# Vector-engine ordering around the variance and root step of the grouped layer norm in part three

A Trainium2 kernel in raw Bass, reviewed for correctness before it was run.

## The reference

~~~python
import numpy as np
import jax
import jax.numpy as jnp
def _softmax(x, axis=-1):
    return jax.nn.softmax(x, axis=axis)
def _gelu(x):
    return jax.nn.gelu(x, approximate=True)
def _silu(x):
    return jax.nn.silu(x)
def _sigmoid(x):
    return jax.nn.sigmoid(x)
def _layernorm(x, axis=-1, eps=1e-05):
    m = jnp.mean(x, axis=axis, keepdims=True)
    v = jnp.var(x, axis=axis, keepdims=True)
    return (x - m) / jnp.sqrt(v + eps)
def _scatter_add(tgt, idx, src, axis=0):
    return tgt.at[idx].add(src)
def _segment_sum(src, seg, n):
    return jax.ops.segment_sum(src, seg, n)
kernel_name = 'mk_adj_resnorm_d2_adj_r2_b460ab'
def setup_inputs(seed: int=0):
    np.random.seed(seed)
    _w = jnp.asarray
    def _rec_inputs():
        import jax
        import jax.numpy as jnp
        _gk = jax.random.key(seed)
        x = -0.0002928 + 1 * jax.random.normal(jax.random.fold_in(_gk, 1), (8, 1024, 128), jnp.float32)
        _a = jax.random.bernoulli(jax.random.fold_in(_gk, 2), 0.00195312, (8, 1024, 1024))
        _a = jnp.logical_or(_a, jnp.swapaxes(_a, -1, -2))
        _a = jnp.logical_or(_a, jnp.eye(1024, dtype=bool))
        _af = _a.astype(jnp.float32)
        _af = _af * jax.random.uniform(jax.random.fold_in(_gk, 3), (8, 1024, 1024), jnp.float32, 0.05, 1)
        adj = _af
        return (x, adj)
    x, adj = _rec_inputs()
    def _L0_gnn_setup():
        import jax, jax.numpy as jnp
        import numpy as np
        EPS = 1e-05
        N_LAYERS_TOTAL = 4
        key = jax.random.key(seed)
        ks = jax.random.split(key, 6)
        B, N, C = (16, 1024, 128)
        x = jax.random.normal(ks[0], (B, N, C), dtype=jnp.float32)
        adj = jax.random.uniform(ks[1], (B, N, N), dtype=jnp.float32)
        W = jax.random.normal(ks[2], (N_LAYERS_TOTAL, C, C), dtype=jnp.float32) * (1.0 / np.sqrt(C))
        b = jnp.zeros((N_LAYERS_TOTAL, C), dtype=jnp.float32)
        gamma = jnp.ones((N_LAYERS_TOTAL, C), dtype=jnp.float32)
        beta = jnp.zeros((N_LAYERS_TOTAL, C), dtype=jnp.float32)
        return {'x': x, 'adj': adj, 'W': W, 'b': b, 'gamma': gamma, 'beta': beta}
    _L0_gnn_all = _L0_gnn_setup()
    _L0_gnn_in = {k: v for k, v in _L0_gnn_all.items() if k in ('W', 'b', 'gamma', 'beta')}
    del _L0_gnn_all
    def _L1_gnn_setup():
        import jax, jax.numpy as jnp
        import numpy as np
        B, T, IN_CH, OUT_CH = (4, 256, 128, 128)
        NEG_INF = -1e+22
        key = jax.random.key(seed)
        kx, ka, kq, kk, kp = jax.random.split(key, 5)
        x = jax.random.normal(kx, (B, T, IN_CH), dtype=jnp.float32)
        adj = jax.random.normal(ka, (B, T, T), dtype=jnp.float32)
        s_qk = float(np.sqrt(6.0 / (IN_CH + OUT_CH)))
        WQ = jax.random.uniform(kq, (IN_CH, OUT_CH), jnp.float32, -s_qk, s_qk)
        WK = jax.random.uniform(kk, (IN_CH, OUT_CH), jnp.float32, -s_qk, s_qk)
        s_p = float(np.sqrt(6.0 / (OUT_CH + 1)))
        p = jax.random.uniform(kp, (OUT_CH,), jnp.float32, -s_p, s_p)
        return {'x': x, 'adj': adj, 'WQ': WQ, 'WK': WK, 'p': p}
    _L1_gnn_all = _L1_gnn_setup()
    _L1_gnn_in = {k: v for k, v in _L1_gnn_all.items() if k in ('WQ', 'WK', 'p')}
    del _L1_gnn_all
    return {'x': x, 'adj': adj, 'L0_gnn_W': _L0_gnn_in['W'], 'L0_gnn_b': _L0_gnn_in['b'], 'L0_gnn_gamma': _L0_gnn_in['gamma'], 'L0_gnn_beta': _L0_gnn_in['beta'], 'L1_gnn_WQ': _L1_gnn_in['WQ'], 'L1_gnn_WK': _L1_gnn_in['WK'], 'L1_gnn_p': _L1_gnn_in['p']}
def reference(x, adj, L0_gnn_W, L0_gnn_b, L0_gnn_gamma, L0_gnn_beta, L1_gnn_WQ, L1_gnn_WK, L1_gnn_p):
    import jax
    import jax.numpy as jnp
    def _L0_gnn_ref(x, adj, W, b, gamma, beta):
        import jax, jax.numpy as jnp
        import numpy as np
        EPS = 1e-05
        N_LAYERS_TOTAL = 4
        h = x
        for i in range(N_LAYERS_TOTAL):
            h = jnp.einsum('bnm,bmc->bnc', adj, h @ W[i]) + b[i]
            h = jax.nn.relu(h)
            mu = jnp.mean(h, axis=(0, 1))
            var = jnp.mean(jnp.square(h - mu), axis=(0, 1))
            h = gamma[i] * (h - mu) * jax.lax.rsqrt(var + EPS) + beta[i]
        return h
    def _L1_gnn_ref(x, adj, WQ, WK, p):
        import jax, jax.numpy as jnp
        import numpy as np
        B, T, IN_CH, OUT_CH = (4, 256, 128, 128)
        NEG_INF = -1e+22
        mask = jnp.where(adj > 0, jnp.float32(0.0), jnp.float32(NEG_INF))
        q = x @ WQ
        k = x @ WK
        h = jax.nn.relu(q[:, None, :, :] + k[:, :, None, :])
        score = jnp.einsum('bijd,d->bij', h, p)
        att = jax.nn.softmax(score + mask, axis=-1)
        return jnp.matmul(att, x)
    x = _layernorm(x + _L0_gnn_ref(x, adj, L0_gnn_W, L0_gnn_b, L0_gnn_gamma, L0_gnn_beta), axis=-1)
    x = _layernorm(x + _L1_gnn_ref(x, adj, L1_gnn_WQ, L1_gnn_WK, L1_gnn_p), axis=-1)
    return x
_drawn_inputs = setup_inputs
def setup_inputs(seed=0):
    import zlib
    import numpy as np
    out = dict(_drawn_inputs(seed))
    spreads = {'L0_gnn_b': (0.0, 0.1), 'L0_gnn_gamma': (1.0, 0.2), 'L0_gnn_beta': (0.0, 0.1)}
    factors = {}
    for name, (base, spread) in spreads.items():
        noise = np.random.default_rng([zlib.crc32(name.encode()), seed]).standard_normal(out[name].shape)
        drawn = base * np.exp(spread * noise) if base else spread * noise
        out[name] = jnp.asarray(drawn.astype(out[name].dtype))
    for name, factor in factors.items():
        out[name] = (out[name] * factor).astype(out[name].dtype)
    return out
~~~

## The kernel before

This version passed the check below.

Parts that the change does not touch are left out, as marked.

~~~python
from contextlib import ExitStack
import numpy as np
import concourse.bass as bass
from concourse import mybir
from concourse.alu_op_type import AluOpType as ALU
ACT = mybir.ActivationFunctionType
AX = mybir.AxisListType
f32, f16, i32 = mybir.dt.float32, mybir.dt.float16, mybir.dt.int32
ds = bass.ds
P = 128
B, N, C = 8, 1024, 128
LAYERS = 4
MT = N // P
NODES = B * N
TILES = NODES // P
HALF = N // 2
QH = MT // 2
CHUNKS = 2 * B
RES = 3
STREAM = B - RES
UNIT = MT * HALF
SUB = UNIT // 2
RING = 4
GROUPS = TILES // RING
QUAD = 4
K = 24
ROUNDS = K // 8
EPS = 1e-5
NEG = -1e22
LIST, OWN, CNT, SELF, ROW = 3 * C, 3 * C + K, 3 * C + K + 1, 3 * C + K + 2, 3 * C + K + 4
INFO = ROW - LIST
# ... lines 32 to 39 left out
def part_one(nc, ctx, io, mem):
    sem = lambda name: ctx.enter_context(nc.semaphore(name))
# ... lines 42 to 78 left out
    NORM_STEPS = 6
# ... lines 80 to 393 left out
def rank_nodes(nc, dve, mem, sums, rank, ext_done, diag_in, cls_ready, cls_full):
# ... lines 395 to 401 left out
    S = E[:, INFO * TILES:(INFO + K) * TILES]
# ... lines 403 to 460 left out
def constants(nc, ctx, mem):
    made = ctx.enter_context(nc.semaphore("made"))
# ... lines 463 to 488 left out
def part_two(nc, ctx, io, mem):
    sem = lambda name: ctx.enter_context(nc.semaphore(name))
# ... lines 491 to 493 left out
    A = mem["A"]
# ... lines 495 to 698 left out
def part_three(nc, ctx, io, mem):
    sem = lambda name: ctx.enter_context(nc.semaphore(name))
    A = mem["A"]
# ... lines 702 to 706 left out
    R = range(RING)
    G = [carve((K + QUAD - 1) * 2 * C) for _ in R]
# ... lines 709 to 719 left out
    veps, std, rstd = carve(RING), carve(RING), carve(RING)
    assert at[0] <= 2 * (RES + 1) * UNIT
    D = [mem["hT"][:, u * (K + 1) * P:(u + 1) * (K + 1) * P] for u in range(2)]
    acc = mem["bank"]
    plan = mem["plan"][0:1, :].rearrange("p (g w) -> p g w", w=2 * RING)
    p_in = sem("p_in")
    mine_in = [sem(f"mine_in{v}") for v in range(2 * RING)]
    slot_in = [sem(f"slot_in{r}") for r in R]
    tile_done = sem("tile_done")
    out_ready = sem("out_ready")
    out_done = [sem(f"out_done{r}") for r in R]
    step = sem("step")
    masked_ready = sem("masked_ready")
    wgt_set = sem("wgt_set")
    diag_ready = sem("diag_ready")
    acc_ready = sem("acc_ready")
    var3 = sem("var3")
    std3 = sem("std3")
    fin = sem("fin")
    pool_on3 = sem("pool_on3")
    block = ctx.enter_context(nc.Block())
    def slots_of(eng, g):
        return load_values(nc, eng, plan[:, ds(g, 1), 0:RING], 1, K)
    def for_slots(eng, n, body):
        body(0)
        for s in range(1, 4):
            with eng.If(n > s):
                body(s)
        with eng.If(n > 4):
            body(4)
            for s in range(5, 8):
                with eng.If(n > s):
                    body(s)
            with eng.If(n > 8):
                body(8)
                for s in range(9, K):
                    with eng.If(n > s):
                        body(s)
                eng.nop()
            eng.nop()
    @block.sync
    def _(sp):
        full = sp.value_load(mem["full"][0:1, 0:1], min_val=0, max_val=NODES)
        with sp.If(full < 1):
            sp.dma_start(minus_p, io["p"].rearrange("(o c) -> o c", o=1).to_broadcast([P, C])).then_inc(p_in, 16)
            def load(i, v, first):
                if not first:
                    sp.wait_ge(tile_done, 2 * RING * (i - 1) + v + 1)
                sp.dma_start(mine[v], io["sorted"][ds((2 * RING * i + v) * P, P), :]).then_inc(mine_in[v], 16)
            for v in range(2 * RING):
                load(0, v, True)
            with sp.Fori(1, GROUPS // 2) as i:
                for v in range(2 * RING):
                    load(i, v, False)
    @block.gpsimd
    def _(pool):
        full = pool.value_load(mem["full"][0:1, 0:1], min_val=0, max_val=NODES)
        with pool.If(full < 1):
            def gathers(i, half, r, n, first):
                if not first:
                    hold(pool, acc_ready, RING * (2 * i + half - 1) + r + 1, pool_on3)
                v = RING * half + r
                hold(pool, mine_in[v], 16 * (i + 1), pool_on3)
                lists = mine[v][:, LIST:LIST + K].bitcast(i32)
                def slot(s):
                    pool.indirect_dma_start(G[r][:, s * 2 * C:(s + 1) * 2 * C], None, io["qx"],
                                            bass.IndirectOffsetOnAxis(ap=lists[:, s:s + 1], axis=0)).then_inc(slot_in[r], 16)
                for_slots(pool, n, slot)
            def scatter(g, half, r):
                hold(pool, out_ready, RING * g + r + 1, pool_on3)
                pool.indirect_dma_start(io["out"], bass.IndirectOffsetOnAxis(ap=home[half][:, r:r + 1].bitcast(i32), axis=0), o[r], None).then_inc(out_done[r], 16)
            def group(i, half, scatters):
                n = slots_of(pool, 2 * i + half)
                for r in R:
                    gathers(i, half, r, n[r], isinstance(i, int) and i + half == 0)
                    if r == 0 and scatters:
                        for k in R:
                            scatter(2 * i + half - 2, half, k)
            for half in range(2):
                group(0, half, False)
            with pool.Fori(1, GROUPS // 2) as i:
                for half in range(2):
                    group(i, half, True)
            for r in R:
                scatter(GROUPS - 2, 0, r)
            for r in R:
                scatter(GROUPS - 1, 1, r)
            for r in R:
                pool.wait_ge(out_done[r], 16 * GROUPS)
    @block.scalar
    def _(act):
        full = act.value_load(mem["full"][0:1, 0:1], min_val=0, max_val=NODES)
        with act.If(full < 1):
            def weights(g, half, r, n, first):
                t, u = RING * g + r, r % 2
                d = den[half][:, r:r + 1]
                act.wait_ge(masked_ready, t + 1)
                nc.scalar.activation(wgt[u], masked[r], ACT.Exp, bias=least[r], scale=-1.0, accum_out=d).then_inc(wgt_set, 1)
                act.wait_ge(wgt_set, 2 * t + 1)
                nc.scalar.activation(own_wgt[u], wgt[u][:, K:K + 1], ACT.Identity, bias=d).then_inc(wgt_set, 1)
                if not first:
                    act.wait_ge(acc_ready, t - 1)
                def diag(s):
                    nc.scalar.activation(D[u][:, s * P:(s + 1) * P], mem["ident"][:, :], ACT.Copy, scale=wgt[u][:, s:s + 1])
                for_slots(act, n, diag)
                act.wait_ge(wgt_set, 2 * t + 2)
                nc.scalar.activation(D[u][:, K * P:(K + 1) * P], mem["ident"][:, :], ACT.Copy, scale=own_wgt[u]).then_inc(diag_ready, 1)
            def group(g, half, first):
                n = slots_of(act, g)
                for r in R:
                    weights(g, half, r, n[r], first and r < 2)
                    if r == 1 and not first:
                        root(g - 1)
            def root(g):
                act.wait_ge(var3, g + 1)
                nc.scalar.activation(std, veps, ACT.Sqrt).then_inc(std3, 1)
            group(0, 0, True)
            group(1, 1, False)
            with act.Fori(1, GROUPS // 2) as i:
                for half in range(2):
                    group(2 * i + half, half, False)
            root(GROUPS - 1)
    @block.tensor
    def _(pe):
        full = pe.value_load(mem["full"][0:1, 0:1], min_val=0, max_val=NODES)
        with pe.If(full < 1):
            def tile_sum(g, half, r, n):
                t, u = RING * g + r, r % 2
                out = acc[RING * half + r][:, 0:C]
                pe.wait_ge(diag_ready, t + 1)
                def slot(s):
                    nc.tensor.matmul(out, D[u][:, s * P:(s + 1) * P], G[r][:, s * 2 * C + C:(s + 1) * 2 * C], start=(s == 0), stop=False)
                for_slots(pe, n, slot)
                nc.tensor.matmul(out, D[u][:, K * P:(K + 1) * P], mine[RING * half + r][:, 2 * C:3 * C], start=False, stop=True).then_inc(acc_ready, 1)
            with pe.Fori(0, GROUPS // 2) as i:
                for half in range(2):
                    n = slots_of(pe, 2 * i + half)
                    for r in R:
                        tile_sum(2 * i + half, half, r, n[r])
    @block.vector
    def _(dve):
        full = dve.value_load(mem["full"][0:1, 0:1], min_val=0, max_val=NODES)
        with dve.If(full < 1):
            for u in range(2):
                nc.vector.memset(score[u], 0.0).then_inc(fin, 1)
            n = slots_of(dve, 0)
            for r in R:
                nc.vector.tensor_scalar(G[r][:, ds(n[r] * 2 * C, (QUAD - 1) * 2 * C)], mem["ones"][:, 0:1].to_broadcast([P, (QUAD - 1) * 2 * C]), 0.0, None, ALU.mult).then_inc(fin, 1)
            dve.wait_ge(p_in, 16)
            nc.vector.tensor_scalar(minus_p, minus_p, -1.0, None, ALU.mult).then_inc(fin, 1)
            dve.wait_ge(fin, RING + 3)
            def scores(g, half, r, n, arrive):
                u, v = r % 2, RING * half + r
                dve.sem_clear(step)
                dve.wait_ge(mine_in[v], 8 * (g - half) + 16)
                k = mine[v][:, 0:C]
                k_quad = mine[v][:, 0:C].rearrange("p (o c) -> p o c", o=1).to_broadcast([P, QUAD, C])
                def add_k(j):
                    q = G[r][:, j * QUAD * 2 * C:(j + 1) * QUAD * 2 * C].rearrange("p (s c) -> p s c", s=QUAD)[:, :, 0:C]
                    nc.vector.tensor_tensor(w[j % 2].rearrange("p (s c) -> p s c", s=QUAD), q, k_quad, ALU.add).then_inc(step, 1)
                def dot(row, s):
                    return nc.vector.scalar_tensor_tensor(row, row, 0.0, minus_p, ALU.max, ALU.mult, accum_out=score[u][:, s:s + 1])
                def quad(j):
                    for s in range(QUAD):
                        last = dot(w[j % 2][:, s * C:(s + 1) * C], j * QUAD + s)
                    last.then_inc(step, 1)
                def more(j):
                    with dve.If(n > QUAD * j):
                        add_k(j)
                        dve.wait_ge(step, 2 * j + 2)
                        quad(j)
                        dve.wait_ge(step, 2 * j + 3)
                        if (j + 1) * QUAD < K:
                            more(j + 1)
                        dve.nop()
                nc.vector.tensor_tensor(w_self, mine[v][:, C:2 * C], k, ALU.add).then_inc(step, 1)
                nc.vector.tensor_scalar(mask[u][:, 0:K], mem["slot"][:, :], mine[v][:, CNT:CNT + 1], -NEG, ALU.is_ge, ALU.mult)
                nc.vector.tensor_copy(mask[u][:, K:K + 1], mine[v][:, SELF:SELF + 1])
                dve.wait_ge(step, 1)
                dot(w_self, K)
                dve.wait_ge(slot_in[r], arrive)
                add_k(0)
                dve.wait_ge(step, 2)
                quad(0)
                dve.wait_ge(step, 3)
                more(1)
                dve.sem_clear(step)
                nc.vector.tensor_tensor_reduce(out=masked[r], in0=score[u], in1=mask[u], scale=1.0, scalar=-NEG * 10, op0=ALU.add, op1=ALU.min,
                                               accum_out=least[r]).then_inc(masked_ready, 1)
            def summed(g, half, r):
                t = RING * g + r
                dve.wait_ge(acc_ready, t + 1)
                nc.vector.tensor_copy(home[half][:, r:r + 1], mine[RING * half + r][:, OWN:OWN + 1]).then_inc(tile_done, 1)
                nc.vector.bn_stats(st[:, 6 * r:6 * r + 6], acc[RING * half + r][:, 0:C]).then_inc(step, 1)
                dve.wait_ge(step, 1)
                nc.vector.bn_aggr(mv[:, 2 * r:2 * r + 2], st[:, 6 * r:6 * r + 6])
                if r == RING - 1:
                    nc.vector.scalar_tensor_tensor(veps, den[half], EPS, den[half], ALU.mult, ALU.mult).then_inc(step, 1)
                    dve.wait_ge(step, 2)
                    nc.vector.tensor_tensor(veps, mv[:, 1:2 * RING:2], veps, ALU.add).then_inc(var3, 1)
                    dve.wait_ge(var3, g + 1)
            def finish(g, half, first):
                dve.wait_ge(std3, g + 1)
                nc.vector.reciprocal(rstd, std).then_inc(fin, 1)
                dve.wait_ge(fin, g + RING + 4)
                for r in R:
                    if not first:
                        dve.wait_ge(out_done[r], 16 * g)
                    nc.vector.tensor_scalar(o[r], acc[RING * half + r][:, 0:C], mv[:, 2 * r:2 * r + 1], rstd[:, r:r + 1], ALU.subtract, ALU.mult).then_inc(out_ready, 1)
            def group(g, half, stage):
                v = load_values(nc, dve, plan[:, ds(g, 1), :], 1, 16 * K * GROUPS)
                for r in R:
                    scores(g, half, r, v[r], v[RING + r])
                    if r < 2:
                        if stage > 0:
                            summed(g - 1, 1 - half, RING - 2 + r)
                    else:
                        if r == 2 and stage > 0:
                            finish(g - 1, 1 - half, stage == 1)
                        summed(g, half, r - 2)
            group(0, 0, 0)
            group(1, 1, 1)
            with dve.Fori(1, GROUPS // 2) as i:
                for half in range(2):
                    group(2 * i + half, half, 2)
            for r in (RING - 2, RING - 1):
                dve.sem_clear(step)
                summed(GROUPS - 1, 1, r)
            finish(GROUPS - 1, 1, False)
def part_four(nc, ctx, io, mem):
    sem = lambda name: ctx.enter_context(nc.semaphore(name))
    A, bank = mem["A"], mem["bank"]
    at = [0]
    def carve(cols):
        a = at[0]
        at[0] += cols
        return A[:, a:a + cols]
    qrow, xrow, qT, xT, kT = (carve(N) for _ in range(5))
    wk = carve(C)
    H, kcol = [carve(N) for _ in range(2)], [carve(1) for _ in range(2)]
    adj, mask, scT, masked, att, attT = (carve(N) for _ in range(6))
    pcol, nmax, den, rden, veps, std, rstd = (carve(1) for _ in range(7))
    st, mv, y, o = carve(6), carve(2), carve(C), carve(C)
    tb, sb_, ab, yb = bank[0:2], bank[2:4], bank[4:6], bank[6]
    d_in = sem("d_in")
    d_adj = sem("d_adj")
    d_out = sem("d_out")
    d_rowT = sem("d_rowT")
    d_colT = sem("d_colT")
    d_k = sem("d_k")
    d_h = sem("d_h")
    d_s = sem("d_s")
    d_sT = sem("d_sT")
    d_sc = sem("d_sc")
    d_m = sem("d_m")
    d_mx = sem("d_mx")
    d_e = sem("d_e")
    d_eT = sem("d_eT")
    d_w = sem("d_w")
    d_y = sem("d_y")
    d_v = sem("d_v")
    d_r = sem("d_r")
    d_o = sem("d_o")
    block = ctx.enter_context(nc.Block())
    qx = io["qx"][0:NODES, :].rearrange("(b t p) c -> b p t c", b=B, p=P)
    adj4 = io["adj"].rearrange("b (t p) m -> b t p m", p=P)
    dve_on4 = sem("dve_on4")
    @block.sync
    def _(sp):
        full = sp.value_load(mem["full"][0:1, 0:1], min_val=0, max_val=NODES)
        with sp.If(full > 0):
            with nc.allow_non_contiguous_dma(reason="one column"):
                sp.dma_start(pcol, io["p"].rearrange("(c o) -> c o", o=1)).then_inc(d_in, 16)
            sp.dma_start(wk, io["WK"]).then_inc(d_in, 16)
            def graph(b, first):
                if not first:
                    sp.wait_ge(d_o, MT * b)
                for dst, c in ((qrow, 0), (xrow, C)):
                    sp.dma_start(dst.rearrange("p (t c) -> p t c", c=C), qx[ds(b, 1), :, :, c:c + C].rearrange("o p t c -> p (o t) c")).then_inc(d_in, 16)
                def load(t):
                    sp.dma_start(adj, adj4[ds(b, 1), ds(t, 1)].rearrange("o u p m -> (o u p) m")).then_inc(d_adj, 16)
                def store(t):
                    sp.wait_ge(d_o, MT * b + t + 1)
                    sp.dma_start(io["out"][ds(b * N + t * P, P), :], o).then_inc(d_out, 16)
                load(0)
                with sp.Fori(0, MT - 1) as t:
                    store(t)
                    load(t + 1)
                store(MT - 1)
            graph(0, True)
            with sp.Fori(1, B) as b:
                graph(b, False)
            sp.wait_ge(d_out, 16 * TILES)
    @block.tensor
    def _(pe):
        full = pe.value_load(mem["full"][0:1, 0:1], min_val=0, max_val=NODES)
        with pe.If(full > 0):
            with pe.Fori(0, B) as b:
                pe.wait_ge(d_in, 32 * b + 64)
                for i in range(6):
                    if i >= 2:
                        pe.wait_ge(d_colT, 6 * b + i - 1)
                    if i >= 4:
                        last = nc.tensor.matmul(tb[i % 2][:, :], wk, xT[:, (i - 4) * HALF:(i - 3) * HALF], start=True, stop=True)
                    else:
                        for t in range(QH):
                            m = (i % 2) * QH + t
                            last = nc.tensor.transpose(tb[i % 2][:, t * P:(t + 1) * P], (qrow, xrow)[i // 2][:, m * C:(m + 1) * C], mem["ident"][:, :])
                    last.then_inc(d_rowT, 1)
                with pe.Fori(0, MT) as t:
                    tile = MT * b + t
                    with pe.Fori(0, P // 2) as i:
                        for u in range(2):
                            pe.wait_ge(d_h, P * tile + 2 * i + u + 1)
                            for j in range(MT):
                                last = nc.tensor.matmul(sb_[j // QH][:, ds(2 * i + u + (j % QH) * P, 1)], H[u][:, j * P:(j + 1) * P], pcol, start=True, stop=True)
                            last.then_inc(d_s, 1)
                    for q in range(2):
                        pe.wait_ge(d_sT, 2 * tile + q + 1)
                        for j in range(QH):
                            last = nc.tensor.transpose(tb[q][:, j * P:(j + 1) * P], scT[:, (q * QH + j) * P:(q * QH + j + 1) * P], mem["ident"][:, :])
                        last.then_inc(d_sc, 1)
                    pe.wait_ge(d_e, tile + 1)
                    for q in range(2):
                        for j in range(QH):
                            last = nc.tensor.transpose(ab[q][:, j * P:(j + 1) * P], att[:, (q * QH + j) * P:(q * QH + j + 1) * P], mem["ident"][:, :])
                        last.then_inc(d_eT, 1)
                    for j in range(MT):
                        if j % QH == 0:
                            pe.wait_ge(d_w, 2 * tile + j // QH + 1)
                        last = nc.tensor.matmul(yb[:, 0:C], attT[:, j * P:(j + 1) * P], xrow[:, j * C:(j + 1) * C], start=(j == 0), stop=(j == MT - 1))
                    last.then_inc(d_y, 1)
    @block.scalar
    def _(act):
        full = act.value_load(mem["full"][0:1, 0:1], min_val=0, max_val=NODES)
        with act.If(full > 0):
            with act.Fori(0, B) as b:
                for i in range(6):
                    act.wait_ge(d_rowT, 6 * b + i + 1)
                    nc.scalar.activation((qT, xT, kT)[i // 2][:, (i % 2) * HALF:(i % 2 + 1) * HALF], tb[i % 2][:, :], ACT.Copy).then_inc(d_colT, 1)
                with act.Fori(0, MT) as t:
                    tile = MT * b + t
                    act.wait_ge(d_s, P * (tile + 1))
                    for q in range(2):
                        nc.scalar.activation(scT[:, q * HALF:(q + 1) * HALF], sb_[q][:, :], ACT.Copy).then_inc(d_sT, 1)
                    act.wait_ge(d_mx, tile + 1)
                    nc.scalar.activation(att, masked, ACT.Exp, bias=nmax, accum_out=den).then_inc(d_e, 1)
                    for q in range(2):
                        act.wait_ge(d_eT, 2 * tile + q + 1)
                        nc.scalar.activation(attT[:, q * HALF:(q + 1) * HALF], ab[q][:, :], ACT.Copy).then_inc(d_w, 1)
                    act.wait_ge(d_v, tile + 1)
                    nc.scalar.activation(std, veps, ACT.Sqrt).then_inc(d_r, 1)
    @block.vector
    def _(dve):
        full = dve.value_load(mem["full"][0:1, 0:1], min_val=0, max_val=NODES)
        with dve.If(full > 0):
            def node(tile, t, i, u, first):
                n = P * tile + 2 * i + u
                if not first:
                    dve.wait_ge(d_s, n - 1)
                nc.vector.tensor_copy(kcol[u], kT[:, ds(t * P + 2 * i + u, 1)]).then_inc(d_k, 1)
                dve.wait_ge(d_k, n + 1)
                nc.vector.tensor_scalar(H[u], qT, kcol[u], 0.0, ALU.add, ALU.max).then_inc(d_h, 1)
            def tile_of(b, t, first_out):
                tile = MT * b + t
                dve.sem_clear(d_m)
                def step(ins, n):
                    ins.then_inc(d_m, 1)
                    dve.wait_ge(d_m, n)
                dve.wait_ge(d_adj, 16 * (tile + 1))
                step(nc.vector.tensor_scalar(mask, adj, 0.0, -NEG, ALU.is_gt, ALU.mult), 1)
                for q in range(2):
                    half = slice(q * HALF, (q + 1) * HALF)
                    dve.wait_ge(d_sc, 2 * tile + q + 1)
                    step(nc.vector.scalar_tensor_tensor(masked[:, half], mask[:, half], NEG, tb[q][:, :], ALU.add, ALU.add), 2 + q)
                step(nc.vector.tensor_reduce(nmax, masked, AX.X, ALU.max), 4)
                nc.vector.tensor_scalar(nmax, nmax, -1.0, None, ALU.mult).then_inc(d_mx, 1)
                dve.wait_ge(d_y, tile + 1)
                step(nc.vector.reciprocal(rden, den), 5)
                step(nc.vector.scalar_tensor_tensor(y, yb[:, 0:C], rden, xrow[:, ds(t * C, C)], ALU.mult, ALU.add), 6)
                step(nc.vector.bn_stats(st, y), 7)
                step(nc.vector.bn_aggr(mv, st), 8)
                nc.vector.tensor_scalar(veps, mv[:, 1:2], EPS, None, ALU.add).then_inc(d_v, 1)
                dve.wait_ge(d_r, tile + 1)
                step(nc.vector.reciprocal(rstd, std), 9)
                if not first_out:
                    dve.wait_ge(d_out, 16 * tile)
                nc.vector.tensor_scalar(o, y, mv[:, 0:1], rstd, ALU.subtract, ALU.mult).then_inc(d_o, 1)
            def whole(b, t, first):
                if first:
                    for u in range(2):
                        node(0, 0, 0, u, True)
                    with dve.Fori(1, P // 2) as i:
                        for u in range(2):
                            node(0, 0, i, u, False)
                else:
                    with dve.Fori(0, P // 2) as i:
                        for u in range(2):
                            node(MT * b + t, t, i, u, False)
                tile_of(b, t, first)
            dve.wait_ge(d_colT, 6)
# ... lines 1121 to 1127 left out
def program(nc, io):
    ctx = ExitStack()
    with ctx:
        sb = lambda name, cols, dt=f32: ctx.enter_context(nc.sbuf_tensor(name, [P, cols], dt))
        mem = {
            "bank": [ctx.enter_context(nc.psum_tensor(f"bank{i}", [P, HALF], f32)) for i in range(8)],
# ... lines 1134 to 1153 left out
_NAMES = (("x", "x"), ("adj", "adj"), ("W", "L0_gnn_W"), ("b", "L0_gnn_b"), ("gamma", "L0_gnn_gamma"), ("beta", "L0_gnn_beta"),
          ("WQ", "L1_gnn_WQ"), ("WK", "L1_gnn_WK"), ("p", "L1_gnn_p"))
def kernel(**inputs):
# ... lines 1157 to 1160 left out
    for short, name in _NAMES:
        a = np.ascontiguousarray(inputs[name])
        arrays[f"in_{short}"] = a
        io[short] = nc.dram_tensor(f"in_{short}", a.shape, mybir.dt.from_np(a.dtype), kind="ExternalInput").ap()
    io["adjT"] = nc.dram_tensor("adj_transposed", [STREAM, 2, P, UNIT], f32, kind="Internal").ap()
    io["qx"] = nc.dram_tensor("rows_qx", [NODES + B, 2 * C], f32, kind="Internal").ap()
    io["sorted"] = nc.dram_tensor("rows_sorted", [NODES, ROW], f32, kind="Internal").ap()
    io["out"] = nc.dram_tensor("out", [NODES, C], f32, kind="ExternalOutput").ap()
# ... lines 1169 to 1172 left out
~~~

## The change

Part three finishes tiles in groups of four. The Vector engine collects mean and variance per tile, adds EPS scaled by the squared softmax denominator, and hands `veps` to the Scalar engine for the square root. It takes the root back in `finish`. The change drops the Vector engine's wait on its own `var3` increment at the end of `summed`, so it can go straight on to the next tile's scores while the addition completes. The hand-over to the Scalar engine and back through `var3` and `std3` is kept.

~~~diff
--- before.py
+++ after.py
@@ -916,9 +916,8 @@
                 if r == RING - 1:
                     nc.vector.scalar_tensor_tensor(veps, den[half], EPS, den[half], ALU.mult, ALU.mult).then_inc(step, 1)
                     dve.wait_ge(step, 2)
                     nc.vector.tensor_tensor(veps, mv[:, 1:2 * RING:2], veps, ALU.add).then_inc(var3, 1)
-                    dve.wait_ge(var3, g + 1)
             def finish(g, half, first):
                 dve.wait_ge(std3, g + 1)
                 nc.vector.reciprocal(rstd, std).then_inc(fin, 1)
                 dve.wait_ge(fin, g + RING + 4)
~~~

## The check

The check is the build for the chip, then a run in the instruction-level simulator with its race detector on. The run must end, and the outputs must be finite and agree with the reference within bounds. The ways it can end:

A. it passes
B. a data race: two accesses to the same memory (SBUF, PSUM or DRAM) that nothing orders, a PSUM bank conflict among them
C. a semaphore race: a wait that different increments can meet, or an increment or clear that is not ordered with a wait and can change what the wait sees
D. deadlock or hang: instructions wait on each other for ever, whether the build finds the cycle, the simulator stops, or the run times out
E. NaN or inf turns up in an output or on the way
F. wrong values: finite, but they differ from the reference by more than the check allows
G. a read of memory that was never written or still holds another tile's data, or an access out of bounds
H. the build refuses the kernel: no space, an operand or instruction that the hardware rules do not allow, or a check of the builder such as low-precision accumulation
I. the chip stops the program with an error

## The review, before the run

The diff removes only `dve.wait_ge(var3, g + 1)`. Here the removed wait can expose a hazard but cannot starve another wait, so the question is which orderings relied on it. The instruction it covered is `tensor_tensor(veps, mv[:, 1:2 * RING:2], veps, ALU.add)`, which reads `mv` and `veps` and writes `veps`. The Vector engine guide warns that same-engine order alone does not protect a read after a write, so each later access needs a real edge.

**`veps`.**
- The Scalar engine reads it in `root`, after `act.wait_ge(var3, g + 1)`. That edge stays.
- The next Vector write is the `scalar_tensor_tensor` of the following group.
- `finish(g)` comes before it and waits `std3 >= g + 1`, which only the Sqrt raises. The Sqrt started after `var3`.
- Addition, Sqrt and next write are therefore chained.
- Inside `summed`, the product into `veps` is still covered by `dve.wait_ge(step, 2)`.

**`mv`.**
- The fourth `bn_aggr` precedes the `scalar_tensor_tensor` whose completion is awaited as `step >= 2`. The addition and `finish` therefore see all four results.
- The next `bn_aggr` into `mv[:, 0:2]` is in `summed(g, half, 0)`, issued after `finish(g - 1, ...)`, which has waited on `std3`. The addition's read is done by then.
- Reads of `mv` by the `o[r]` instructions come before the awaited `bn_stats`, as they did before.

**Work now overlapping the addition.**
- After the fourth `summed` comes `scores(g, half, 2, ...)`. It writes `w_self`, `mask[0]`, `w`, `score[0]`, `masked[2]` and `least[2]`.
- None of these is `veps` or `mv`. They come out of the same carving in sequence.
- Reuse of `score[0]` and `mask[0]` from r=0 is separated by the step waits of r=1. Reuse of `score[1]` and `mask[1]` at r=3 is separated by the `bn_stats` wait in the intervening `summed`.
- The last group runs `summed(GROUPS - 1, 1, 3)` and goes directly into `finish`, which begins with `dve.wait_ge(std3, g + 1)`. That is the same chain.

**`step` and its clears (the least trusted place).**
- `scores` opens with `dve.sem_clear(step)`, now immediately behind the unawaited addition.
- The addition increments `var3`, not `step`.
- `bn_stats` takes `step` to 1 and the product takes it to 2. Both values are awaited before the addition, so no `step` increment is outstanding at the clear.
- For r = 0, 1, 2 the passing version already had the same form: `wait_ge(step, 1)`, an unawaited `bn_aggr`, then the clear.

**Counts.**
- GROUPS is 64 / 4 = 16.
- `var3` gets 16 increments. ACT runs `root(0)` to `root(14)` from groups 1 to 15, plus `root(GROUPS - 1)`, so `std3` reaches 16.
- `finish` runs for g = 0 to 15, and its last wait is 16.
- `fin` starts at 2 + 4 + 1 = RING + 3 = 7. The wait `g + RING + 4` is 8 to 23 and matches one reciprocal per group.
- `var3` has one incrementing engine, and two consecutive increments are separated by the `std3` wait. No wait can be met by a different increment.

**Other buffers.**
- `std`: Sqrt(g) overwrites it after `var3 = g + 1`. That increment comes from an addition issued after the awaited reciprocal of g - 1. Safe.
- `den[half]`: the addition does not read it, and the product that does is awaited. Safe.
- PSUM `acc`: banks alternate by half. A bank is rewritten only after `masked_ready` of group g + 2, which the Vector engine issues after `finish(g)`. Unchanged.
- `home`, `tile_done`, `out_ready` and `out_done` do not involve the removed wait. Safe.

**Build and numerics.** No new operand, shape or value is introduced. The arithmetic is identical and every read sees the same data.

The removed wait duplicated an ordering that the round trip through the Scalar engine supplies before any dependent use.

Chances: A 94%, B 3%, C 1.5%, D 0.4%, E 0.2%, F 0.5%, G 0.2%, H 0.1%, I 0.1%.
Forecast: A.

## The result

The version passed the check.

## An earlier try

An earlier version of this change failed with a data race:

~~~text
RaceCondition: Single-core race (core 0)
READ(A) without proper synchronization with prior op WRITE(A) which is DVE instruction #1939, but this READ is only synchronized with DVE instructions through #1936.
Prior Instruction I-12507 : DVE BNStats out=[dt.float32@A_set+29724:[[32768, 128], [1, 6]]] in=[dt.float32@bank6_set:[[512, 128], [1, 128]]]  update:S[step]++1
Current Instruction I-12509 : DVE BNStatsAggregate wait:S[step]>=1 out=[dt.float32@A_set+29740:[[32768, 128], [1, 2]]] in=[dt.float32@A_set+29724:[[32768, 128], [1, 6]]] 
~~~

From that version to this one:

~~~diff
--- before.py
+++ after.py
@@ -935,21 +935,21 @@
                     else:
                         if r == 2 and stage > 0:
                             finish(g - 1, 1 - half, stage == 1)
                         summed(g, half, r - 2)
             group(0, 0, 0)
             group(1, 1, 1)
             with dve.Fori(1, GROUPS // 2) as i:
                 for half in range(2):
                     group(2 * i + half, half, 2)
-            summed(GROUPS - 1, 1, RING - 2)
-            dve.sem_clear(step)
-            summed(GROUPS - 1, 1, RING - 1)
+            for r in (RING - 2, RING - 1):
+                dve.sem_clear(step)
+                summed(GROUPS - 1, 1, r)
             finish(GROUPS - 1, 1, False)
 def part_four(nc, ctx, io, mem):
     sem = lambda name: ctx.enter_context(nc.semaphore(name))
     A, bank = mem["A"], mem["bank"]
     at = [0]
     def carve(cols):
         a = at[0]
         at[0] += cols
         return A[:, a:a + cols]
~~~

## Why

The removed `dve.wait_ge(var3, g + 1)` stood directly behind `nc.vector.tensor_tensor(veps, mv[:, 1:2 * RING:2], veps, ALU.add).then_inc(var3, 1)`. On the Vector engine it ordered that addition and nothing else new, because `dve.wait_ge(step, 2)` had already covered everything before it. The kernel passed with the wait and passes without it, so this check does not need it.

**What replaces it.**
- The Scalar engine still waits `act.wait_ge(var3, g + 1)` before `nc.scalar.activation(std, veps, ACT.Sqrt).then_inc(std3, 1)`. `finish` still opens with `dve.wait_ge(std3, g + 1)`.
- The next write of `veps` is the product in `summed` for tile 3 of the following group. It is issued after that `finish`.
- The next write of an `mv` element that the addition reads is the `bn_aggr` of `summed(g, half, 0)`. In `group` it stands right behind `finish(g - 1, 1 - half, stage == 1)`.
- Inside the loop there is a second cover. `scores` for r = 2 raises `step` with the `w_self` sum and waits `dve.wait_ge(step, 1)`. The tool message counts Vector synchronisation as "through #1936", that is, as a prefix of the engine's instructions, so this wait reaches back over the addition.
- After the last group the `step` wait of `scores` is missing and the `std3` round trip remains, because `finish(GROUPS - 1, 1, False)` follows at once.

**Inside the pair.** `dve.wait_ge(step, 2)` makes the product visible to the addition. It also covers the fourth `bn_aggr`, issued before the product. The Trainium skill's page "VectorE: DVE Perf Modes" says the drain between Vector instructions does not make a same-engine read after write safe. Dropping this wait should therefore be a race on `veps` (not run).

**The `step` counts.** `summed` waits for absolute values, 1 and 2, so it is right only if `step` is 0 on entry. In the loop, `scores` clears `step` after its last `step` wait, and nothing raises `step` between that clear and the `summed` that follows. The tail has no `scores`, so it needs its own clears.

The earlier try shows what happens otherwise. Its shown difference from this version is the tail alone, so it too lacked the `var3` wait. Group 15 ends with `scores` for r = 3, then `summed` for tile 1, which leaves `step` at 1. `summed(GROUPS - 1, 1, RING - 2)` then issued `bn_stats`, and its `wait_ge(step, 1)` was already met by the old 1. So `bn_aggr` read `st` without order.

The message names bank6, which is `RING * half + r` for half 1 and r = 2. The st and mv offsets differ by 16, which also gives r = 2 if `mv` is carved right after `st`. Every in-loop `summed` on that bank follows a clear, so the failing call is the one in the tail.

The passing tail clears before each of its two calls. Every increment before each clear has been awaited: `bn_stats` by `wait_ge(step, 1)`, and `bn_aggr` raises nothing.

**What would break it.** For `veps` the `std3` edge would be gone, but the product would still stand behind the `dve.wait_ge(acc_ready, t + 1)` of tile 3. That count comes through `diag_ready` from Scalar instructions issued after the Sqrt, because `root(g - 1)` runs before the weights of tiles 2 and 3.

**Not settled.** No run leaves out the `std3` wait, so the runs do not separate the covers in the loop. The earlier try's first report concerns `st` and `step`. It neither supports nor contradicts the removal itself.

## On a chip

No chip run is shown, and a simulator pass does not tell whether dropping the wait saves any time. By the code, every later use of `veps` and `mv` still rests on semaphores rather than on Vector issue order, which is what the Trainium skill's page "VectorE: DVE Perf Modes" asks for a same-engine read after a write on trn2; how the overlap behaves on silicon was not run.

## The review in hindsight

The forecast was right. The deciding step was following `veps` from the addition through `var3`, the Sqrt and `std3` to `finish`, and noting that `finish` precedes the next product: "Addition, Sqrt and next write are therefore chained." The `mv` argument, placing the next `bn_aggr` behind `finish(g - 1, ...)`, is equally sound. The `var3`, `std3` and `fin` counts hold.

There is one real gap, in the place the review itself trusted least. It says "`bn_stats` takes `step` to 1 and the product takes it to 2", which assumes `step` is 0 on entry to `summed`, and it gives no line for that. In the loop the line is the closing `dve.sem_clear(step)` of `scores`. In the tail it is the clear inside `for r in (RING - 2, RING - 1):`. The review took the last group straight to "`summed(GROUPS - 1, 1, 3)`" and never mentioned the call before it. That call, without its clear, is where the earlier version raced. The clears are in the printed code, so the conclusion stood, but the suspicion was not closed.

It also missed the second cover, the `step` wait inside `scores` for r = 2, which orders the addition in the loop without the Scalar engine.

## What to carry to other kernels

When a wait of an engine other than the Tensor engine on its own increment is removed, list what that instruction, and every earlier one of the engine that no other wait already covers, reads and writes, and find for each next access a remaining wait or an explicit drain that reaches back over it; for a round trip through another engine, check that the other engine waits for that instruction's completion and that the wait for its answer stands before the access. Where waits use absolute values on a semaphore that is cleared, check its value on entry at every call, the tail after the loop included: a standing 1 meets `wait_ge(step, 1)` before the new `bn_stats` is done, as the earlier try showed.
